# A change to a kernel

A Trainium2 kernel in raw Bass. Each change is traced through the code before it is run; then its result is given, and at the end why.

## The inputs

From the reference program:

~~~python
kernel_name = 'mk_prb_d1_jaxref_r8_f0496d'
_drawn_inputs = setup_inputs
def setup_inputs(seed: int=0):
    np.random.seed(seed)
    _w = jnp.asarray
    def _L0_attn_setup():
        import jax, jax.numpy as jnp
        import numpy as np
        import math
        NUM_HEADS = 16
        def get_slopes(n):
            def pow2(n):
                start = 2 ** (-2 ** (-(math.log2(n) - 3)))
                return [start * start ** i for i in range(n)]
            if math.log2(n).is_integer():
                return pow2(n)
            c = 2 ** math.floor(math.log2(n))
            return pow2(c) + get_slopes(2 * c)[0::2][:n - c]
        key = jax.random.key(seed)
        ks = jax.random.split(key, 5)
        B, T, C = (2, 256, 128)
        return {'x': jax.random.normal(ks[0], (B, T, C), dtype=jnp.float32), 'W_qkv': jax.random.normal(ks[1], (C, 3 * C), dtype=jnp.float32) * 0.02, 'b_qkv': jax.random.normal(ks[2], (3 * C,), dtype=jnp.float32) * 0.02, 'W_proj': jax.random.normal(ks[3], (C, C), dtype=jnp.float32) * 0.02, 'b_proj': jax.random.normal(ks[4], (C,), dtype=jnp.float32) * 0.02}
    _L0_attn_in = _L0_attn_setup()
    def _L0_ffn_setup():
        import jax, jax.numpy as jnp
        import numpy as np
        B, S, D_MODEL, D_FF, E, R, TOP_K = (4, 256, 128, 512, 8, 16, 2)
        key = jax.random.key(seed)
        ks = jax.random.split(key, 9)
        sd = 1.0 / np.sqrt(D_MODEL)
        return {'hidden_states': jax.random.normal(ks[0], (B, S, D_MODEL), jnp.float32), 'wi': jax.random.normal(ks[1], (D_FF, D_MODEL), jnp.float32) * sd, 'bi': jax.random.normal(ks[2], (D_FF,), jnp.float32) * 0.01, 'wo': jax.random.normal(ks[3], (D_MODEL, D_FF), jnp.float32) * (1.0 / np.sqrt(D_FF)), 'bo': jax.random.normal(ks[4], (D_MODEL,), jnp.float32) * 0.01, 'lora_A': jax.random.normal(ks[5], (E, R, D_MODEL), jnp.float32) * sd, 'lora_B': jax.random.normal(ks[6], (E, D_FF, R), jnp.float32) * 0.02, 'gate_w': jax.random.normal(ks[7], (E, D_MODEL), jnp.float32) * sd, 'gate_b': jax.random.normal(ks[8], (E,), jnp.float32) * 0.01}
    _L0_ffn_in = _L0_ffn_setup()
    _d = {'L0_attn_x': _L0_attn_in['x'], 'L0_attn_W_qkv': _L0_attn_in['W_qkv'], 'L0_attn_b_qkv': _L0_attn_in['b_qkv'], 'L0_attn_W_proj': _L0_attn_in['W_proj'], 'L0_attn_b_proj': _L0_attn_in['b_proj'], 'L0_ffn_wi': _L0_ffn_in['wi'], 'L0_ffn_bi': _L0_ffn_in['bi'], 'L0_ffn_wo': _L0_ffn_in['wo'], 'L0_ffn_bo': _L0_ffn_in['bo'], 'L0_ffn_lora_A': _L0_ffn_in['lora_A'], 'L0_ffn_lora_B': _L0_ffn_in['lora_B'], 'L0_ffn_gate_w': _L0_ffn_in['gate_w'], 'L0_ffn_gate_b': _L0_ffn_in['gate_b']}
    _x0 = _d['L0_attn_x']
    _d['L0_attn_x'] = jax.random.normal(jax.random.fold_in(jax.random.key(seed), 1), (4, 1024, 128), dtype=_x0.dtype)
    del _x0
    return _d
def setup_inputs(seed=0):
    import zlib
    import numpy as np
    out = dict(_drawn_inputs(seed))
    spreads = {}
    factors = {'L0_attn_W_qkv': 8.0,
     'L0_attn_b_qkv': 8.0,
     'L0_attn_W_proj': 8.0,
     'L0_attn_b_proj': 3.608,
     'L0_ffn_bi': 8.0,
     'L0_ffn_bo': 6.361,
     'L0_ffn_gate_b': 26.795}
    for name, (base, spread) in spreads.items():
        noise = np.random.default_rng([zlib.crc32(name.encode()), seed]).standard_normal(out[name].shape)
        drawn = base * np.exp(spread * noise) if base else spread * noise
        out[name] = jnp.asarray(drawn.astype(out[name].dtype))
    for name, factor in factors.items():
        out[name] = (out[name] * factor).astype(out[name].dtype)
    return out
~~~

## The kernel

This version passes the check below. Parts that the changes do not touch are left out, as marked.

~~~python
from contextlib import ExitStack
import numpy as np
import concourse.bass as bass
from concourse import mybir
F32 = mybir.dt.float32
BF16 = mybir.dt.bfloat16
ALU = mybir.AluOpType
ACT = mybir.ActivationFunctionType
AX_X = mybir.AxisListType.X
P = 128
B, T, C, H, D = 4, 1024, 128, 16, 8
E, R, F = 8, 16, 512
NT = T // P
TILES = B * NT
CT = 4
CHUNK = CT * P
CHUNKS = TILES // CT
PAIRS = H // 2
UNITS = B * PAIRS
COMBOS_Q = (0, 0, 1, 1, 0, 2)
COMBOS_K = (0, 1, 0, 1, 2, 0)
NC = len(COMBOS_Q)
QK = NC * D
MX = 3
BR = 12
MAIN = 2 * (QK + MX)
ALL = MAIN + 2 * BR
STEP = 32
RING = 3
PROBS = 8
LAG = 2
VP = 32
MAX_LINKS = 5
LOADS = 7
HALVES = 2 * NT * 2
EPS = 1e-5
SCALE = 1.0 / float(np.sqrt(D))
BV, BP, BO, GB = 0, C, 2 * C, 3 * C
BQ, BK, BI = 0, 1, 2
XV, XA, XG = 0, C, 2 * C
XW = 2 * C + E
FIRST_HALVES = [(v, a, j, h) for v, a in ((0, 0), (0, 1), (1, 0)) for j in range(NT) for h in range(2)]
FFN_STEPS = 3 * (F // P)
EARLY_HALVES = {CHUNKS - 2: [0] * 6 + [1] * (FFN_STEPS - 6) + [4] + [1] * CT,
                CHUNKS - 1: [1] * 2 + [2] * (FFN_STEPS - 2) + [4] + [2] * CT}
EARLY_SUM = sum(sum(v) for v in EARLY_HALVES.values())
def wait(eng, sem, value):
    if isinstance(value, int) and value <= 0:
        return
    eng.wait_ge(sem, value)
def chunks(body, eng, ends=1):
    for c in range(ends):
        body(c, c % 2)
    with eng.Fori(0, CHUNKS // 2 - ends) as t:
        for k in range(ends, ends + 2):
            body(t * 2 + k, k % 2)
    for c in range(CHUNKS - ends, CHUNKS):
        body(c, c % 2)
def build(nc, x, w_q, w_k, w_x, w_i, w_b, w_o, w_p, bias_rows, bias_cols, ident_in, iota_in,
          q_rows, k_rows, const_rows, factors, out):
    with ExitStack() as ctx:
        def sb(name, shape, dt=F32):
            return ctx.enter_context(nc.sbuf_tensor(name, shape, dt))
        def sem(name):
            return ctx.enter_context(nc.semaphore(name))
        q_parts = nc.dram_tensor("q_parts", (UNITS, 2, NC, D, T), BF16, kind="Internal").ap()
        k_parts = nc.dram_tensor("k_parts", (UNITS, 2, NC, D, T), BF16, kind="Internal").ap()
# ... lines 68 to 83 left out
        psum = ctx.enter_context(nc.psum_tensor("psum", [P, 8, 512], F32))
# ... lines 85 to 89 left out
        with ExitStack() as ph:
            def tmp(name, shape, dt=F32):
                return ph.enter_context(nc.sbuf_tensor(name, shape, dt))
# ... lines 93 to 121 left out
            W_LOADS = 11
            LN_STEPS = 6
            GROUPS = (slice(0, NT), slice(NT, TILES))
            def centre(dve, b):
                g = slice(b * NT, (b + 1) * NT)
                dve.wait_ge(s_x[b], 16)
                nc.vector.tensor_reduce(sums[:, g], acc[:, g, :], AX_X, ALU.add).then_inc(s_sum, 1)
                dve.wait_ge(s_sum, b + 1)
                nc.vector.tensor_scalar(mean[:, g], sums[:, g], 1.0 / C, None, ALU.mult).then_inc(s_mean, 1)
                dve.wait_ge(s_mean, b + 1)
                nc.vector.tensor_tensor(
                    xc[:, g, :], acc[:, g, :], mean[:, g].unsqueeze(2).to_broadcast([P, NT, C]),
                    ALU.subtract).then_inc(s_xc, 1)
            def square(act, b):
                act.wait_ge(s_xc, b + 1)
                for n in range(b * NT, (b + 1) * NT):
                    nc.scalar.activation(heads_out[:, n % NT, b * C:(b + 1) * C], xc[:, n, :], ACT.Square,
                                         accum_out=ssq[:, n:n + 1]).then_inc(s_ssq, 1)
            def variance(dve, k):
                g = GROUPS[k]
                dve.wait_ge(s_ssq, g.stop)
                nc.vector.tensor_scalar(var[:, g], ssq[:, g], 1.0 / C, EPS, ALU.mult, ALU.add).then_inc(s_chain, 1)
            def root_of(act, k):
                act.wait_ge(s_chain, LN_STEPS * k + 1)
                nc.scalar.activation(root[:, GROUPS[k]], var[:, GROUPS[k]], ACT.Sqrt).then_inc(s_root, 1)
            def refine(dve, k):
                g, done = GROUPS[k], LN_STEPS * k + 1
                dve.wait_ge(s_root, k + 1)
                nc.vector.reciprocal(rinv[:, g], root[:, g]).then_inc(s_chain, 1)
                dve.wait_ge(s_chain, done + 1)
                nc.vector.tensor_tensor(quo[:, g], var[:, g], rinv[:, g], ALU.mult).then_inc(s_chain, 1)
                dve.wait_ge(s_chain, done + 2)
                nc.vector.tensor_tensor(total[:, g], quo[:, g], root[:, g], ALU.add).then_inc(s_chain, 1)
                dve.wait_ge(s_chain, done + 3)
                nc.vector.tensor_scalar(root2[:, g], total[:, g], 0.5, None, ALU.mult).then_inc(s_chain, 1)
                dve.wait_ge(s_chain, done + 4)
                nc.vector.reciprocal(rstd[:, g], root2[:, g]).then_inc(s_chain, 1)
            def wait_norms(eng):
                eng.wait_ge(s_xc, B)
                eng.wait_ge(s_chain, LN_STEPS * len(GROUPS))
            def make_constants(dve):
                dve.wait_ge(s_w, 16 * W_LOADS)
                nc.vector.tensor_scalar(bqs[:, :], bcol[:, BQ:BQ + 1], SCALE, None, ALU.mult).then_inc(s_const, 1)
                nc.vector.tensor_copy(ident_b[:, :], ident[:, :]).then_inc(s_const, 1)
                nc.vector.tensor_scalar(bo2[:, :], brow[:, BO:BO + C], 2.0, None, ALU.mult).then_inc(s_const, 1)
            def wait_weights(eng):
                eng.wait_ge(s_w, 16 * W_LOADS)
            def wait_constants(eng):
                eng.wait_ge(s_const, 4)
            def blank_values(pool):
                nc.gpsimd.memset(v_stage[:, :, :, :, :], 0.0).then_inc(v_zero, 1)
                pool.wait_ge(v_zero, 1)
                nc.gpsimd.memset(v_stage[:, :, :, :, D:D + 1], 1.0).then_inc(v_zero, 1)
                nc.gpsimd.memset(m_pad[:, :], 0.0).then_inc(v_zero, 1)
                nc.gpsimd.memset(nought[:, :, :], 0.0).then_inc(v_zero, 1)
                pool.wait_ge(v_zero, 4)
# ... lines 178 to 186 left out
                def _(sp):
                    for b in range(B):
                        sp.dma_start(acc[:, b * NT:(b + 1) * NT, :], x_v[b]).then_inc(s_x[b], 16)
                    for dst, src in ((wq, w_q), (wk, w_k), (wx, w_x), (wi, w_i), (wb, w_b), (wp, w_p),
                                     (brow, bias_rows), (bcol, bias_cols), (ident, ident_in)):
                        sp.dma_start(dst[:, :], src).then_inc(s_w, 16)
                    sp.dma_start(wo[:, :, :], w_o).then_inc(s_w, 16)
                    sp.dma_start(iota[:, :, :], iota_in).then_inc(s_w, 16)
                @block.gpsimd
                def _(pool):
                    nc.gpsimd.memset(k_stage[:, :, :, :, :], 0.0).then_inc(k_blank, 1)
                @block.vector
                def _(dve):
                    nc.vector.memset(total[:, 0:1], 1.0).then_inc(s_const, 1)
                    centre(dve, 0)
                    variance(dve, 0)
                    refine(dve, 0)
                @block.scalar
                def _(act):
                    act.wait_ge(s_const, 1)
                    nc.scalar.activation(rinv[:, 0:1], total[:, 0:1], ACT.Sqrt)
                    square(act, 0)
                    root_of(act, 0)
# ... lines 210 to 215 left out
def number(t, v):
    return t * RING + v
def slot_of(v):
    return v % RING
def fill(t, v):
    return t + (v // RING + 1)
# ... lines 222 to 240 left out
    def products(a):
        return slice(a * QK, (a + 1) * QK)
    def most(a):
        return slice(2 * QK + a * MX, 2 * QK + (a + 1) * MX)
    def bias(a):
        return slice(MAIN + a * BR, MAIN + (a + 1) * BR)
    def stage_fixed(sp):
        sp.wait_ge(k_blank, 1)
        for slot in range(RING):
            for a in range(2):
                sp.dma_start(q_stage[bias(a), slot], q_bias).then_inc(fixed, 16)
                for form in range(2):
                    sp.dma_start(k_stage[most(a), slot, a, form], bits[0, 0:MX]).then_inc(fixed, 16)
# ... lines 254 to 269 left out
    def max_half(pe, t, v, a, j, h, bank):
        u, slot = number(t, v), slot_of(v)
        if j == 0 and a == 0 and h == 0:
            pe.wait_ge(staged[slot], fill(t, v) * (LOADS * 16))
        if isinstance(u, int) and u == 0 and a == 0 and j == 0 and h == 0:
            pe.wait_ge(fixed, 16 * RING * 6)
        for s0, s1, form, rows in regions_by_keys(j, h):
            ins = nc.tensor.matmul(
                psum[:, bank, s0 - h * 512:s1 - h * 512],
                q_stage[0:rows, slot, j * P:(j + 1) * P],
                k_stage[0:rows, slot, a, form, s0:s1], start=True, stop=True)
        ins.then_inc(half_ready, 1)
    def first_half(pe, v, a, j, h, bank):
        wait(pe, half_used, v * HALVES + (a * NT + j) * 2 + h - 1)
        max_half(pe, 0, v, a, j, h, bank + h)
    def reduce_half(dve, t, v, a, j, h, bank):
        u, slot = number(t, v), slot_of(v)
        dve.wait_ge(half_ready, u * HALVES + (a * NT + j) * 2 + h + 1)
        nc.vector.tensor_reduce(negmax[:, slot, a, j, h:h + 1], psum[:, bank, :], AX_X, ALU.max,
                                negate=True).then_inc(half_used, 1)
        if a == 1 and j == NT - 1 and h == 1:
            dve.wait_ge(half_used, (u + 1) * HALVES)
            wait(dve, m_chain, u * MAX_LINKS)
            nc.vector.tensor_tensor(m_min[:, :, :], negmax[:, slot, :, :, 0], negmax[:, slot, :, :, 1],
                                    ALU.min).then_inc(m_ready, 1)
    def stage_maxima(sp, t, v):
        u, slot = number(t, v), slot_of(v)
        wait(sp, mt_copied, u + 1)
        sp.dma_start(q_stage[2 * QK:MAIN, slot, :], m_rows[:, :]).then_inc(m_staged[slot], 16)
    def stage_values(pool, t, v):
        u, slot = number(t, v), slot_of(v)
        wait(pool, pv_done, (u - RING + 1) * NT)
        nc.gpsimd.tensor_copy(
            v_stage[:, slot, :, :, 0:D].rearrange("p n a d -> p (n a) d"),
            values[:, bass.ds(u, 1)].rearrange("p o n a d -> p (o n a) d")).then_inc(v_staged, 1)
# ... lines 305 to 307 left out
        def link(ins):
            ins.then_inc(m_chain, 1)
            k[0] += 1
            wait(pool, m_chain, u * MAX_LINKS + k[0])
# ... lines 312 to 318 left out
    def turn_maxima(pe, t, v, bank):
        u = number(t, v)
        pe.wait_ge(m_chain, (u + 1) * MAX_LINKS)
        nc.tensor.transpose(psum[:, bank].bitcast(BF16)[:, 0:P], m_pad[:, :],
                            ident_b[:, :]).then_inc(mt_ready, 1)
    def copy_maxima(act, t, v, bank):
        u = number(t, v)
        act.wait_ge(mt_ready, u + 1)
        if not (isinstance(t, int) and v == 0):
            act.wait_ge(m_staged[slot_of(v - 1)], fill(t, v - 1) * 16)
        nc.scalar.activation(m_rows[:, :], psum[:, bank].bitcast(BF16)[0:2 * 3 * NT, 0:P], ACT.Copy).then_inc(mt_copied, 1)
# ... lines 330 to 338 left out
def phase1(nc, ph, sem, psum, acc, values, brow, bcol, ident, xc, wq, wk, wx, wi, wb, wo, iota,
           bqs, bo2, rstd, norms, q_parts, k_parts, steps):
    def tmp(name, shape, dt=F32):
        return ph.enter_context(nc.sbuf_tensor(name, shape, dt))
# ... lines 343 to 354 left out
    swap = tmp("swap", [P, CT, E])
    rest = tmp("rest", [P, CT, E])
    shifted = tmp("shifted", [P, CT, E])
    expd = tmp("expd", [P, CT, E])
# ... lines 359 to 390 left out
    NF = F // P
    VX_BANKS = (3, 4, 0, 3)
    SWAPPED, SHIFTED = 12, 14
    PICK = 18
    def beyond(c):
        return isinstance(c, int) and c >= CHUNKS
    def early(c):
        return isinstance(c, int) and c in EARLY_HALVES
    with nc.Block() as block:
        @block.gpsimd
        def _(pool):
            def norm(c, par):
                wait(pool, xt_ready, c - 1)
                if isinstance(c, int) and c == NT // CT:
                    norms.wait(pool)
                nc.gpsimd.tensor_tensor(
                    xn[:, par], xc[:, bass.ds(c * CT, CT), :],
                    rstd[:, bass.ds(c * CT, CT)].unsqueeze(2).to_broadcast([P, CT, C]), ALU.mult).then_inc(xn_ready, 1)
            def residual(c):
                nc.gpsimd.tensor_tensor(
                    acc[:, bass.ds(c * CT, CT), :], acc[:, bass.ds(c * CT, CT), :],
                    brow[:, BP:BP + C].unsqueeze(1).to_broadcast([P, CT, C]), ALU.add).then_inc(res_ready, 1)
            def mask(c, par):
                wait(pool, vx_copied, (c + 1) * CT)
                wait(pool, pick, c * PICK + SWAPPED)
                wait(pool, mt_ready, 2 * c)
                for j, sel in enumerate((hot[:, 0], swap[:, :])):
                    nc.gpsimd.tensor_tensor(
                        masked[:, j].rearrange("p n (e r) -> p (n e) r", r=R),
                        xa[:, par].rearrange("p n (e r) -> p (n e) r", r=R),
                        sel.rearrange("p n e -> p (n e)").unsqueeze(2).to_broadcast([P, CT * E, R]),
                        ALU.mult).then_inc(mask_ready, 1)
            def hidden(c, fs):
                for f in fs:
                    wait(pool, in2_used, c * NF + f + 1)
                    if f == 0:
                        wait(pool, y_ready, c)
                    nc.gpsimd.tensor_tensor(hid[:, f], relu[:, f % 2, 0], relu[:, f % 2, 1],
                                            ALU.add).then_inc(hid_ready, 1)
# ... lines 430 to 434 left out
            def body(c, par):
                if not beyond(c + 2):
                    norm(c + 2, par)
                hidden(c, range(NF // 2))
                if not beyond(c + 1):
                    mask(c + 1, 1 - par)
                hidden(c, range(NF // 2, NF))
                residual(c)
# ... lines 443 to 447 left out
        def _(pe):
            def turn_x(c, par):
                pe.wait_ge(xn_ready, c + 1)
                wait(pe, xt_copied, c)
                wait(pe, vx_copied, (c - 1) * CT + 3)
                for n in range(CT):
                    last = nc.tensor.transpose(psum[:, 0, n * P:(n + 1) * P], xn[:, par, n], ident[:, :])
                last.then_inc(xt_ready, 1)
            def products(c, par):
                pe.wait_ge(xt_copied, c + 1)
                for j, w in enumerate((wq, wk)):
                    wait(pe, qk_copied, 2 * c + j - 1)
                    nc.tensor.matmul(psum[:, 1 + j, :], w[:, :], xnT[:, par], start=True, stop=True).then_inc(qk_ready, 1)
                if not (isinstance(c, int) and c < 2):
                    pe.wait_ge(mt_copied, 2 * c)
                for n in range(CT):
                    if n != 2:
                        wait(pe, vx_copied, c * CT + n // 3)
                    nc.tensor.matmul(psum[:, VX_BANKS[n], 0:XW], xnT[:, par, n * P:(n + 1) * P], wx[:, :],
                                     start=True, stop=True).then_inc(vx_ready, 1)
            def turn_masked(c):
                if isinstance(c, int) and c == 0:
                    pe.wait_ge(vx_copied, 2 * CT)
                for j in range(2):
                    pe.wait_ge(mask_ready, 2 * c + j + 1)
                    for n in range(CT):
                        last = nc.tensor.transpose(psum[:, 3 + j, n * P:(n + 1) * P], masked[:, j, n], ident[:, :])
                    last.then_inc(mt_ready, 1)
            halves = iter(FIRST_HALVES)
            taken = {c: iter(plan) for c, plan in EARLY_HALVES.items()}
            def maxima(c):
                if early(c):
                    for _ in range(next(taken[c])):
                        steps.first_half(pe, *next(halves), 0)
# ... lines 482 to 486 left out
                def first_expert(f):
                    wait(pe, in2_used, c * NF + f - 1)
                    fs = slice(f * P, (f + 1) * P)
                    nc.tensor.matmul(psum[:, 6 + f % 2, :], wi[:, fs], xnT[:, par], start=True, stop=False)
                    maxima(c)
                    nc.tensor.matmul(psum[:, 6 + f % 2, :], wb[:, fs], maskedT[:, 0], start=False,
                                     stop=True).then_inc(in_ready, 1)
                    maxima(c)
                def second_expert(f):
                    pe.wait_ge(in1_used, c * NF + f + 1)
                    fs = slice(f * P, (f + 1) * P)
                    nc.tensor.matmul(psum[:, 6 + f % 2, :], wb[:, fs], maskedT[:, 1], start=False, stop=True,
                                     skip_group_check=True).then_inc(in_ready, 1)
                    maxima(c)
# ... lines 501 to 505 left out
            def output(c):
                wait(pe, y_chain, 2 * c - 1)
                pe.wait_ge(hid_ready, (c + 1) * NF)
                for n in range(CT):
                    for f in range(NF):
                        last = nc.tensor.matmul(psum[:, 5, n * P:(n + 1) * P], hid[:, f, n * P:(n + 1) * P],
                                                wo[:, f], start=(f == 0), stop=(f == NF - 1))
                    maxima(c)
                last.then_inc(y_ready, 1)
# ... lines 515 to 519 left out
            def body(c, par):
                hidden(c, par)
                if not beyond(c + 2):
                    turn_x(c + 2, par)
                if not beyond(c + 1):
                    turn_masked(c + 1)
                if not beyond(c + 2):
                    products(c + 2, par)
                maxima(c)
                output(c)
# ... lines 530 to 534 left out
            def copy_x(c, par):
                act.wait_ge(xt_ready, c + 1)
                wait(act, in_ready, 2 * NF * (c - 1))
                nc.scalar.activation(xnT[:, par], psum[:, 0, :], ACT.Copy).then_inc(xt_copied, 1)
            def copy_qk(c, par):
                for j, (bias, scale) in enumerate(((bqs[:, :], SCALE), (bcol[:, BK:BK + 1], 1.0))):
                    act.wait_ge(qk_ready, 2 * c + j + 1)
                    wait(act, split, 10 * (c - 1) - 5 * (1 - j))
                    nc.scalar.activation(proj[:, par, j], psum[:, 1 + j, :], ACT.Identity, bias=bias,
                                         scale=scale).then_inc(qk_copied, 1)
            def gate(c):
                act.wait_ge(pick, c * PICK + SHIFTED)
                nc.scalar.activation(expd[:, :, :], shifted[:, :, :], ACT.Exp).then_inc(exps, 1)
                nc.scalar.activation(egap[:, :], gap[:, :], ACT.Exp).then_inc(exps, 1)
            def copy_masked(c):
                wait(act, in_ready, 2 * NF * c)
                for j in range(2):
                    act.wait_ge(mt_ready, 2 * c + j + 1)
                    nc.scalar.activation(maskedT[:, j], psum[:, 3 + j, :], ACT.Copy).then_inc(mt_copied, 1)
            def body(c, par):
                for f in range(0, NF, 2):
                    for k in range(2):
                        act.wait_ge(in_ready, 2 * (c * NF + f) + k + 1)
                        wait(act, hid_ready, c * NF + f + k - 1)
                        nc.scalar.activation(relu[:, k, 0], psum[:, 6 + k, :], ACT.Relu,
                                             bias=bcol[:, BI + f + k:BI + f + k + 1]).then_inc(in1_used, 1)
                    for k in range(2):
                        act.wait_ge(in_ready, 2 * (c * NF + f) + k + 3)
                        nc.scalar.activation(relu[:, k, 1], psum[:, 6 + k, :], ACT.Relu,
                                             bias=bcol[:, BI + f + k:BI + f + k + 1]).then_inc(in2_used, 1)
                    if f == 0 and not beyond(c + 1):
                        gate(c + 1)
                if not beyond(c + 2):
                    copy_x(c + 2, par)
                if not beyond(c + 1):
                    copy_masked(c + 1)
                if not beyond(c + 2):
                    copy_qk(c + 2, par)
            copy_x(0, 0)
            norms.square(act, 1)
            norms.wait_constants(act)
            copy_qk(0, 0)
            norms.square(act, 2)
            copy_x(1, 1)
            norms.square(act, 3)
            norms.root_of(act, 1)
            copy_masked(0)
            gate(0)
            copy_qk(1, 1)
            chunks(body, act, 2)
            steps.copy_maxima(act, 0, 0, 2)
        @block.vector
        def _(dve):
            def copy_products(c, par):
                for n in range(CT):
                    dve.wait_ge(vx_ready, c * CT + n + 1)
                    bank = psum[:, VX_BANKS[n]]
                    nc.vector.tensor_tensor(
                        values[:, bass.ds((c // 2) * PAIRS, PAIRS), bass.ds((c % 2) * CT + n, 1)].rearrange(
                            "p u o a d -> p (u o) (a d)"),
                        bank[:, XV:XV + C].rearrange("p (u w) -> p u w", u=PAIRS),
                        brow[:, BV:BV + C].rearrange("p (u w) -> p u w", u=PAIRS), ALU.add)
                    nc.vector.tensor_tensor(logit[:, par, n], bank[:, XG:XG + E], brow[:, GB:GB + E], ALU.add)
                    if n == 0:
                        wait(dve, mask_ready, 2 * c - 2)
                    nc.vector.tensor_copy(xa[:, par, n], bank[:, XA:XA + C]).then_inc(vx_copied, 1)
            def split_qk(c, par):
                for j in range(2):
                    dve.wait_ge(qk_copied, 2 * c + j + 1)
                    k0 = 2 * 5 * c + 5 * j
                    wait(dve, parts_out[j], 16 * NC * c)
                    nc.vector.tensor_copy(parts[:, j, 0], proj[:, par, j]).then_inc(split, 1)
                    dve.wait_ge(split, k0 + 1)
                    nc.vector.tensor_tensor(res[:, j, 0], proj[:, par, j], parts[:, j, 0], ALU.subtract).then_inc(split, 1)
                    dve.wait_ge(split, k0 + 2)
                    nc.vector.tensor_copy(parts[:, j, 1], res[:, j, 0]).then_inc(split, 1)
                    dve.wait_ge(split, k0 + 3)
                    nc.vector.tensor_tensor(res[:, j, 1], res[:, j, 0], parts[:, j, 1], ALU.subtract).then_inc(split, 1)
                    dve.wait_ge(split, k0 + 4)
                    nc.vector.tensor_copy(parts[:, j, 2], res[:, j, 1]).then_inc(split, 1)
            def wide(a):
                return a.unsqueeze(2).to_broadcast([P, CT, E])
            def linker(c, step):
                def link(ins):
                    ins.then_inc(pick, 1)
                    step[0] += 1
                    dve.wait_ge(pick, c * PICK + step[0])
                return link
            def choose(c, par):
                step = [0]
                link = linker(c, step)
                wait(dve, mask_ready, 2 * c)
                dve.wait_ge(vx_copied, CT * (c + 1))
                link(nc.vector.tensor_reduce(top[:, 0], logit[:, par], AX_X, ALU.max))
                source = logit[:, par]
                for j in range(2):
                    link(nc.vector.tensor_tensor(below[:, :, :], source, wide(top[:, j]), ALU.is_lt))
                    link(nc.vector.scalar_tensor_tensor(
                        cand[:, :, :].rearrange("p n e -> p (n e)"), below[:, :, :].rearrange("p n e -> p (n e)"),
                        float(E), iota[:, :, :].rearrange("p n e -> p (n e)"), ALU.mult, ALU.add))
                    link(nc.vector.tensor_reduce(first[:, j], cand[:, :, :], AX_X, ALU.min))
                    link(nc.vector.tensor_tensor(hot[:, j], iota[:, :, :], wide(first[:, j]), ALU.is_equal))
                    if j == 0:
                        link(nc.vector.scalar_tensor_tensor(
                            rest[:, :, :].rearrange("p n e -> p (n e)"), hot[:, 0].rearrange("p n e -> p (n e)"),
                            -3e38, logit[:, par].rearrange("p n e -> p (n e)"), ALU.mult, ALU.add))
                        link(nc.vector.tensor_reduce(top[:, 1], rest[:, :, :], AX_X, ALU.max))
                        source = rest[:, :, :]
                link(nc.vector.tensor_tensor(swap[:, :, :], hot[:, 1], hot[:, 0], ALU.subtract))
                assert step[0] == SWAPPED
                link(nc.vector.tensor_tensor(shifted[:, :, :], logit[:, par], wide(top[:, 0]), ALU.subtract))
                link(nc.vector.tensor_tensor(gap[:, :], top[:, 1], top[:, 0], ALU.subtract))
                assert step[0] == SHIFTED
            def gate_sum(c, par):
                step = [SHIFTED]
                link = linker(c, step)
                dve.wait_ge(exps, 2 * c + 2)
                wait(dve, y_chain, 2 * (c - 1))
                link(nc.vector.tensor_reduce(esum[:, :], expd[:, :, :], AX_X, ALU.add))
                link(nc.vector.reciprocal(einv[:, :], esum[:, :]))
                link(nc.vector.tensor_scalar(etop[:, :], egap[:, :], 1.0, None, ALU.add))
                link(nc.vector.tensor_tensor(vsum[:, par], etop[:, :], einv[:, :], ALU.mult))
                assert step[0] == PICK
            def add_output(c, par):
                wait(dve, y_chain, 2 * c)
                dve.wait_ge(y_ready, c + 1)
                nc.vector.tensor_tensor(outb[:, :, :], psum[:, 5, :].rearrange("p (n d) -> p n d", n=CT),
                                        bo2[:, :].unsqueeze(1).to_broadcast([P, CT, C]), ALU.add).then_inc(y_chain, 1)
                dve.wait_ge(y_chain, 2 * c + 1)
                dve.wait_ge(res_ready, c + 1)
                for n in range(CT):
                    tile = acc[:, bass.ds(c * CT + n, 1), :].rearrange("p o d -> p (o d)")
                    last = nc.vector.scalar_tensor_tensor(tile, outb[:, n], vsum[:, par, n:n + 1], tile,
                                                          ALU.mult, ALU.add)
                last.then_inc(y_chain, 1)
            norms.centre(dve, 1)
            norms.make_constants(dve)
            norms.wait_constants(dve)
            for b in range(2, B):
                norms.centre(dve, b)
            copy_products(0, 0)
            choose(0, 0)
            norms.variance(dve, 1)
            copy_products(1, 1)
            norms.refine(dve, 1)
            split_qk(0, 0)
            gate_sum(0, 0)
            choose(1, 1)
            split_qk(1, 1)
            halves = iter(FIRST_HALVES)
            def body(c, par):
                if early(c):
                    for _ in range(sum(EARLY_HALVES[c])):
                        half = next(halves)
                        steps.reduce_half(dve, 0, *half, half[-1])
                if not beyond(c + 1):
                    gate_sum(c + 1, 1 - par)
                if not beyond(c + 2):
                    copy_products(c + 2, par)
                    choose(c + 2, par)
                    split_qk(c + 2, par)
                add_output(c, par)
            chunks(body, dve, 2)
            dve.wait_ge(y_chain, 2 * CHUNKS)
        @block.sync
        def _(sp):
            def store(c):
                for j, (dst, combos) in enumerate(((q_parts, COMBOS_Q), (k_parts, COMBOS_K))):
                    view = dst.rearrange("(b u) a c d t -> b c (u a) d t", b=B)
                    sp.wait_ge(split, 10 * c + 5 * j + 5)
                    for m, part in enumerate(combos):
                        sp.dma_start(
                            view[bass.ds(c // 2, 1), m, :, :, bass.ds((c % 2) * CHUNK, CHUNK)].rearrange(
                                "o g d t -> (o g) d t"),
                            parts[:, j, part]).then_inc(parts_out[j], 16)
            steps.stage_fixed(sp)
            first = NT // CT
            for c in range(first):
                store(c)
            for j in range(2):
                sp.wait_ge(parts_out[j], 16 * NC * first)
            steps.stage(sp, 0, 0)
            steps.stage(sp, 0, 1)
            with sp.Fori(0, CHUNKS - first) as c:
                store(c + first)
            for j in range(2):
                sp.wait_ge(parts_out[j], 16 * NC * CHUNKS)
            steps.stage_maxima(sp, 0, 0)
def phase2(nc, sem, psum, values, heads_out, ident, ident_b, k_stage, q_stage, v_stage, factor,
           acc, wp, out, steps):
    with ExitStack() as ph:
        def tmp(name, shape, dt=F32):
            return ph.enter_context(nc.sbuf_tensor(name, shape, dt))
        probs = tmp("probs", [P, PROBS, 2, CHUNK])
        y_cols = tmp("y_cols", [P, CHUNK])
        y_turned = tmp("y_turned", [P, CT, 4, D + 1])
        y_inv = tmp("y_inv", [P, CT, 4])
        turned = tmp("turned", [P, 2, CHUNK])
        s_ready = sem("scores_in_psum")
        e_ready = sem("exponentials")
        d_ready = sem("diagonal_done")
        m_staged, v_staged, mt_copied = steps.m_staged, steps.v_staged, steps.mt_copied
        pv_done, yt_copied = steps.pv_done, steps.yt_copied
        y_done = sem("y_normalised")
        y_copied = sem("y_copied")
        yt_ready = sem("y_t_in_psum")
        y_inverse = sem("y_inverse")
        turn_ready = sem("heads_t_in_psum")
        turn_copied = sem("heads_t_copied")
        last_copied = sem("last_heads_t_copied")
        out_ready = sem("projection_in_psum")
        out_added = sem("projection_added")
        stored = sem("output_stored")
        EARLY = CHUNKS - NT // CT
        TURN_BANK = [4] * (EARLY + 1) + [0]
        OUT_BANK = [5] * (EARLY + 1) + [1]
        TILE_STEPS = 2 * NT
        y_ps = psum[:, 6]
        IN_TURN = (7, 4, 5)
        TURNS = HALVES + 2
        Y_STEP, MAX_STEP = 4, 6
        Y_TURN, M_TURN = 4 * (Y_STEP + 1), 4 * (MAX_STEP + 1) + 1
        LAST_TURN = (UNITS - 1 + Y_TURN) % len(IN_TURN)
        def bank_of(v, turn):
            return IN_TURN[(v + turn) % len(IN_TURN)]
        def half_turn(i, k):
            n = 4 * i + k
            return n + (n >= Y_TURN) + (n + 1 >= M_TURN)
        def half_of(t, v, i, k):
            j, h = 2 * (i % CT) + k // 2, k % 2
            if i < CT:
                return None if beyond(t, v + 1) else (t, v + 1, 1, j, h)
            return None if beyond(t, v + 2) else (t, v + 2, 0, j, h)
        def beyond(t, v):
            return isinstance(t, int) and v >= UNITS
        def final(t, v):
            return isinstance(t, int) and v == UNITS - 1
        def units(body, eng):
            body(0, 0)
            body(0, 1)
            with eng.Fori(0, (UNITS - 5) // RING) as t:
                for v in range(2, RING + 2):
                    body(t, v)
            for v in range(UNITS - 3, UNITS):
                body(0, v)
        def norm_y(eng, tensor_tensor, t, v):
            u = number(t, v)
            eng.wait_ge(y_inverse, u + 1)
            for a in range(2):
                tensor_tensor(
                    heads_out[:, :, bass.ds(u * 2 * D + a * D, D)].rearrange("p (c q) d -> p c q d", c=2),
                    y_turned[:, :, 2 * a:2 * a + 2, 0:D].rearrange("p q c d -> p c q d"),
                    y_inv[:, :, 2 * a:2 * a + 2].rearrange("p q c -> p c q").unsqueeze(3).to_broadcast(
                        [P, 2, CT, D]), ALU.mult).then_inc(y_done, 1)
        with nc.Block() as block:
            @block.sync
            def _(sp):
                def body(t, v):
                    if not beyond(t, v + 2):
                        steps.stage(sp, t, v + 2)
                    if not beyond(t, v + 1):
                        steps.stage_maxima(sp, t, v + 1)
                units(body, sp)
                for c in range(CHUNKS):
                    sp.wait_ge(out_added, c + 1)
                    sp.dma_start(out.rearrange("b (n p) d -> p (b n) d", p=P)[:, c * CT:(c + 1) * CT, :],
                                 acc[:, c * CT:(c + 1) * CT, :]).then_inc(stored, 16)
                sp.wait_ge(stored, 16 * CHUNKS)
            @block.gpsimd
            def _(pool):
                def body(t, v):
                    u, slot = number(t, v), slot_of(v)
                    for i in range(NT):
                        c = i // CT
                        wait(pool, e_ready, u * TILE_STEPS + 2 * i + c + 1)
                        tile = probs[:, (2 * i + c) % PROBS, :, (i % CT) * P:(i % CT + 1) * P]
                        nc.gpsimd.tensor_tensor(tile, tile, factor[:, slot], ALU.mult).then_inc(d_ready, 1)
                        if i == 1 and not beyond(t, v + 2):
                            steps.stage_values(pool, t, v + 2)
                        if i == NT // 2 and not beyond(t, v + 1):
                            steps.part_maxima(pool, t, v + 1)
                        if i == 5 and not (isinstance(t, int) and v == 0):
                            norm_y(pool, nc.gpsimd.tensor_tensor, t, v - 1)
                units(body, pool)
            @block.tensor
            def _(pe):
                def scores(t, v, i, c, a):
                    u, slot = number(t, v), slot_of(v)
                    n = 2 * i + c
                    if n == 0 and a == 0:
                        pe.wait_ge(m_staged[slot], fill(t, v) * 16)
                    if a == 0:
                        wait(pe, e_ready, u * TILE_STEPS + n - 1)
                    for t0, t1, form, rows in regions_by_queries(i, c):
                        ins = nc.tensor.matmul(
                            psum[:, 2 * c + a, t0 - c * 512:t1 - c * 512],
                            k_stage[0:rows, slot, a, form, i * P:(i + 1) * P],
                            q_stage[0:rows, slot, t0:t1], start=True, stop=True)
                    if a == 1:
                        ins.then_inc(s_ready, 1)
                def weigh(t, v, i):
                    u, slot = number(t, v), slot_of(v)
                    if i == 0:
                        pe.wait_ge(v_staged, u + 1)
                        wait(pe, y_copied, u)
                    pe.wait_ge(e_ready, u * TILE_STEPS + 2 * i + 2)
                    pe.wait_ge(d_ready, u * NT + i + 1)
                    for a in range(2):
                        for c in range(2):
                            g = 32 * (2 * a + c)
                            ins = nc.tensor.matmul(y_ps[g:g + VP, :], v_stage[:, slot, i, a, :],
                                                   probs[:, (2 * i + c) % PROBS, a, :],
                                                   start=(i == 0), stop=(i == NT - 1))
                    ins.then_inc(pv_done, 1)
                def wait_turn(t, v, turn):
                    u = number(t, v)
                    halves = turn - (turn > Y_TURN) - (turn > M_TURN)
                    prev, pu = turn - len(IN_TURN), u
                    if prev < 0:
                        prev, pu = prev + TURNS, u - 1
                    last = isinstance(u, int) and pu * TURNS + prev >= (UNITS - 2) * TURNS + half_turn(CT, 0)
                    if isinstance(u, int) and (last or pu < 0 or (pu == 0 and prev == Y_TURN)):
                        wait(pe, steps.half_used, min(UNITS * HALVES, HALVES * (u + 1) + 16 + max(halves - 2, 0)))
                        wait(pe, yt_copied, u if turn > Y_TURN else u - 1)
                        wait(pe, mt_copied, min(UNITS, u + 2 if turn > M_TURN else u + 1))
                    elif prev == Y_TURN:
                        wait(pe, yt_copied, pu)
                    elif prev == M_TURN:
                        wait(pe, mt_copied, pu + 2)
                    else:
                        n = prev - (prev > Y_TURN) - (prev > M_TURN)
                        wait(pe, steps.half_used, HALVES * (pu + 1) + 16 + n + 1)
                def turn_y(t, v, bank):
                    u = number(t, v)
                    pe.wait_ge(y_copied, u + 1)
                    for q in range(CT):
                        ins = nc.tensor.transpose(psum[:, bank, q * P:(q + 1) * P], y_cols[:, q * P:(q + 1) * P],
                                                  ident[:, :])
                    ins.then_inc(yt_ready, 1)
                def turn_heads(c):
                    batch = c * CT // NT
                    pe.wait_ge(y_done, 2 * PAIRS * (batch + 1))
                    wait(pe, turn_copied, min(c, EARLY))
                    if c == 0:
                        pe.wait_ge(steps.half_used, UNITS * HALVES)
                        pe.wait_ge(mt_copied, UNITS)
                        pe.wait_ge(yt_copied, UNITS - 2)
                    for n in range(CT):
                        ins = nc.tensor.transpose(psum[:, TURN_BANK[c], n * P:(n + 1) * P],
                                                  heads_out[:, c * CT % NT + n, batch * C:(batch + 1) * C],
                                                  ident[:, :])
                    ins.then_inc(turn_ready, 1)
                def project(c):
                    if c == CHUNKS - 1:
                        pe.wait_ge(last_copied, 1)
                    else:
                        pe.wait_ge(turn_copied, c + 1)
                    wait(pe, out_added, min(c, EARLY))
                    for n in range(CT):
                        ins = nc.tensor.matmul(psum[:, OUT_BANK[c], n * P:(n + 1) * P],
                                               turned[:, c % 2, n * P:(n + 1) * P], wp[:, :], start=True, stop=True)
                    ins.then_inc(out_ready, 1)
                rest = FIRST_HALVES[EARLY_SUM:]
                for half in rest:
                    steps.first_half(pe, *half, 4)
                def body(t, v):
                    start = isinstance(t, int) and v == 0
                    for i in range(NT):
                        def max_part(k):
                            half = half_of(t, v, i, k)
                            if half is not None:
                                wait_turn(t, v, half_turn(i, k))
                                steps.max_half(pe, *half, bank_of(v, half_turn(i, k)))
                        max_part(0)
                        if i >= LAG:
                            weigh(t, v, i - LAG)
                        elif not start:
                            weigh(t, v - 1, NT + i - LAG)
                        max_part(1)
                        scores(t, v, i, 0, 0)
                        scores(t, v, i, 0, 1)
                        max_part(2)
                        scores(t, v, i, 1, 0)
                        scores(t, v, i, 1, 1)
                        max_part(3)
                        if i == Y_STEP and not start:
                            wait_turn(t, v, Y_TURN)
                            turn_y(t, v - 1, bank_of(v, Y_TURN))
                        if i == MAX_STEP and not beyond(t, v + 1):
                            wait_turn(t, v, M_TURN)
                            steps.turn_maxima(pe, t, v + 1, bank_of(v, M_TURN))
                        if final(t, v):
                            if 1 <= i <= EARLY:
                                project(i - 1)
                            if i < EARLY:
                                turn_heads(i)
                units(body, pe)
                for i in range(NT - LAG, NT):
                    weigh(0, UNITS - 1, i)
                pe.wait_ge(yt_copied, UNITS - 1)
                turn_y(0, UNITS - 1, IN_TURN[LAST_TURN])
                turn_heads(EARLY)
                turn_heads(EARLY + 1)
                project(EARLY)
                project(EARLY + 1)
            @block.scalar
            def _(act):
                def copy_y(t, v):
                    u = number(t, v)
                    act.wait_ge(pv_done, (u + 1) * NT)
                    wait(act, yt_ready, u)
                    nc.scalar.activation(y_cols[:, :], y_ps, ACT.Copy).then_inc(y_copied, 1)
                def copy_yt(t, v, bank):
                    u = number(t, v)
                    act.wait_ge(yt_ready, u + 1)
                    wait(act, y_done, 2 * u)
                    nc.scalar.activation(y_turned[:, :, :, :].rearrange("p q g w -> p (q g) w"),
                                         psum[:, bank].rearrange("p (g w) -> p g w", w=VP)[:, :, 0:D + 1],
                                         ACT.Copy).then_inc(yt_copied, 1)
                def body(t, v):
                    u = number(t, v)
                    for i in range(NT):
                        for c in range(2):
                            n = 2 * i + c
                            act.wait_ge(s_ready, u * TILE_STEPS + n + 1)
                            wait(act, pv_done, u * NT + i + 1 - PROBS // 2)
                            nc.scalar.activation(
                                probs[:, n % PROBS], psum[:, 2 * c:2 * c + 2, :], ACT.Exp).then_inc(e_ready, 1)
                            if n == 1 and not (isinstance(t, int) and v == 0):
                                copy_y(t, v - 1)
                        if i == Y_STEP and not (isinstance(t, int) and v == 0):
                            copy_yt(t, v - 1, bank_of(v, Y_TURN))
                        if i == MAX_STEP and not beyond(t, v + 1):
                            steps.copy_maxima(act, t, v + 1, bank_of(v, M_TURN))
                units(body, act)
                copy_y(0, UNITS - 1)
                copy_yt(0, UNITS - 1, IN_TURN[LAST_TURN])
                act.wait_ge(turn_ready, EARLY + 1)
                nc.scalar.activation(turned[:, EARLY % 2], psum[:, TURN_BANK[EARLY]], ACT.Copy).then_inc(turn_copied, 1)
            @block.vector
            def _(dve):
                def invert_sums(t, v):
                    u = number(t, v)
                    wait(dve, y_done, 2 * u)
                    dve.wait_ge(yt_copied, u + 1)
                    nc.vector.reciprocal(y_inv[:, :, :], y_turned[:, :, :, D]).then_inc(y_inverse, 1)
                def copy_turned(c):
                    dve.wait_ge(turn_ready, c + 1)
                    wait(dve, out_ready, c - 1)
                    nc.vector.tensor_copy(turned[:, c % 2], psum[:, TURN_BANK[c]]).then_inc(
                        last_copied if c == CHUNKS - 1 else turn_copied, 1)
                def add_projection(c):
                    dve.wait_ge(out_ready, c + 1)
                    tiles = acc[:, c * CT:(c + 1) * CT, :].rearrange("p n d -> p (n d)")
                    nc.vector.tensor_tensor(tiles, psum[:, OUT_BANK[c]], tiles, ALU.add).then_inc(out_added, 1)
                for half in FIRST_HALVES[EARLY_SUM:]:
                    steps.reduce_half(dve, 0, *half, 4 + half[-1])
                def body(t, v):
                    for i in range(NT):
                        for k in range(4):
                            if half_of(t, v, i, k) is not None:
                                steps.reduce_half(dve, *half_of(t, v, i, k), bank_of(v, half_turn(i, k)))
                        if i == 5 and not (isinstance(t, int) and v == 0):
                            invert_sums(t, v - 1)
                        if final(t, v):
                            if 1 <= i <= EARLY:
                                add_projection(i - 1)
                            if i < EARLY:
                                copy_turned(i)
                units(body, dve)
                invert_sums(0, UNITS - 1)
                norm_y(dve, nc.vector.tensor_tensor, 0, UNITS - 1)
                copy_turned(EARLY + 1)
                add_projection(EARLY)
                add_projection(EARLY + 1)
def regions_by_keys(j, h):
    lo, hi = h * 512, h * 512 + 512
    spans = ((0, j * P, 1, ALL), (j * P, (j + 1) * P, 0, ALL), ((j + 1) * P, T, 0, MAIN))
    return [(max(lo, s0), min(hi, s1), form, rows) for s0, s1, form, rows in spans if max(lo, s0) < min(hi, s1)]
def regions_by_queries(i, c):
    lo, hi = c * 512, c * 512 + 512
    spans = ((0, i * P, 0, MAIN), (i * P, (i + 1) * P, 0, ALL), ((i + 1) * P, T, 1, ALL))
    return [(max(lo, t0), min(hi, t1), form, rows) for t0, t1, form, rows in spans if max(lo, t0) < min(hi, t1)]
def rounded(v):
    bits = np.asarray(v, np.float32).view(np.uint32)
    return ((bits + 0x7FFF + ((bits >> 16) & 1)) & 0xFFFF0000).astype(np.uint32).view(np.float32)
def constants():
    def parts3(v):
        v = np.asarray(v, np.float32)
        a = rounded(v)
        b = rounded(v - a)
        return a, b, rounded(v - a - b)
    def bits(v):
        return (rounded(v).view(np.uint32) >> 16).astype(np.uint16)
    start = 2.0 ** (-2.0 ** (-(np.log2(H) - 3)))
    slopes = np.array([start * start ** i for i in range(H)]).astype(np.float32)
    pos = np.arange(T)
    lane = pos % P
    steps = range(1, P // STEP)
    q_rows = np.zeros((BR, T), np.float32)
    for m in steps:
        q_rows[m - 1] = lane >= m * STEP
    q_rows[3:6] = 1.0
    q_rows[6:9] = lane
    q_rows[9:12] = (pos // P - NT // 2) * P
    k_rows = np.zeros((H, BR, 2, T), np.float32)
    factors = np.zeros((P, H, P), np.float32)
    s_l, t_l = np.arange(P)[:, None], np.arange(P)[None, :]
    for h in range(H):
        step = rounded(slopes[h:h + 1] * np.float32(STEP))[0]
        for m in steps:
            k_rows[h, m - 1, 0] = np.where(lane < m * STEP, -step, 0.0)
        k_rows[h, 3:6, 1] = parts3(slopes[h] * (pos - T // 2).astype(np.float32))
        for p, part in enumerate(parts3(slopes[h:h + 1])):
            k_rows[h, 6 + p, 1] = -part[0]
            k_rows[h, 9 + p, 1] = -part[0]
        stairs = sum(((s_l < m * STEP) & (t_l >= m * STEP)).astype(np.float64) for m in steps)
        factors[:, h] = np.exp(float(slopes[h]) * np.minimum(s_l - t_l, 0) + float(step) * stairs)
    const_rows = np.stack([np.ones((2 * MX, T), np.float32), np.zeros((2 * MX, T), np.float32)])
    return dict(ident_in=np.eye(P, dtype=np.float32),
                iota_in=np.ascontiguousarray(np.broadcast_to(np.arange(E, dtype=np.float32), (P, CT, E))),
                q_rows=bits(q_rows), k_rows=bits(k_rows).reshape(PAIRS, 2, BR, 2, T),
                const_rows=bits(const_rows),
                factors=factors.reshape(P, PAIRS, 2, P).transpose(1, 0, 2, 3))
def kernel(L0_attn_x, L0_attn_W_qkv, L0_attn_b_qkv, L0_attn_W_proj, L0_attn_b_proj, L0_ffn_wi, L0_ffn_bi,
           L0_ffn_wo, L0_ffn_bo, L0_ffn_lora_A, L0_ffn_lora_B, L0_ffn_gate_w, L0_ffn_gate_b):
    import concourse.bacc as _bacc
    from concourse.bass_utils import run_bass_kernel_spmd as _run
    w_qkv, b_qkv = np.asarray(L0_attn_W_qkv), np.asarray(L0_attn_b_qkv)
    row = np.concatenate([b_qkv[2 * C:], np.asarray(L0_attn_b_proj), np.asarray(L0_ffn_bo),
                          np.asarray(L0_ffn_gate_b)])
    laid = dict(
        x=np.asarray(L0_attn_x),
        w_q=w_qkv[:, 0:C], w_k=w_qkv[:, C:2 * C],
        w_x=np.concatenate([w_qkv[:, 2 * C:], np.asarray(L0_ffn_lora_A).reshape(E * R, C).T,
                            np.asarray(L0_ffn_gate_w).T], axis=1),
        w_i=np.asarray(L0_ffn_wi).T,
        w_b=np.asarray(L0_ffn_lora_B).transpose(0, 2, 1).reshape(E * R, F),
        w_o=np.asarray(L0_ffn_wo).T.reshape(F // P, P, C).transpose(1, 0, 2),
        w_p=np.asarray(L0_attn_W_proj),
        bias_rows=np.broadcast_to(row, (P, row.shape[0])),
        bias_cols=np.concatenate([b_qkv[0:2 * C].reshape(2, C).T, np.asarray(L0_ffn_bi).reshape(F // P, P).T], axis=1),
    )
    laid.update(constants())
    nc = _bacc.Bacc("TRN2", target_bir_lowering=False, num_devices=1)
    arrays, args = {}, {}
    for name, a in laid.items():
        a = np.ascontiguousarray(a)
        arrays[f"in_{name}"] = a
        args[name] = nc.dram_tensor(f"in_{name}", a.shape, mybir.dt.from_np(a.dtype), kind="ExternalInput").ap()
    args["out"] = nc.dram_tensor("out", (B, T, C), F32, kind="ExternalOutput").ap()
    build(nc, **args)
    r = _run(nc, [arrays], core_ids=[0])
    return r.results[0]["out"]
~~~

## The check

Each version is built for the chip and then run in the instruction-level simulator with its race detector on. The run must end, and the outputs must be finite and agree with the reference within bounds. A version can fail by a data race, a semaphore race, a deadlock, NaN or inf, wrong values, a read of memory that it has not written, or a refusal by the build. The simulator fills memory that was never written with NaN and refuses most reads of bytes that still belong to an earlier tile. The race detector takes semaphore waits and drains, with what follows from them, as order. Queue order serves between TensorE's matmuls and transposes, except in the row-tile case below; on another engine it does not order a compute instruction's write after an earlier compute instruction's read, whatever the distance. It also counts as data races, when nothing orders them, two engines on one PSUM bank and 32-partition quadrant, reads included; two matmuls from different row tiles of one tiling mode into one bank and quadrant; and two Pool instructions in which different Q7 cores both read or both write the same 16 partitions, the cores being counted from each operand's start partition. A wait on an engine's compute instruction covers its earlier compute instructions. Most reads of SBUF or PSUM bytes last written under another tensor's name are refused, padding included.

## Change 1, to the kernel above

~~~diff
--- before.py
+++ after.py
@@ -752,7 +752,7 @@
         y_ps = psum[:, 6]
         IN_TURN = (7, 4, 5)
         TURNS = HALVES + 2
-        Y_STEP, MAX_STEP = 4, 6
+        Y_STEP, MAX_STEP = 3, 6
         Y_TURN, M_TURN = 4 * (Y_STEP + 1), 4 * (MAX_STEP + 1) + 1
         LAST_TURN = (UNITS - 1 + Y_TURN) % len(IN_TURN)
         def bank_of(v, turn):
~~~

### Trace

1. One hunk: `Y_STEP, MAX_STEP = 4, 6` becomes `3, 6`. It changes `Y_TURN` from 20 to 16 and leaves `M_TURN` at 29. It also changes `half_turn`, `LAST_TURN`, `bank_of(v, Y_TURN)`, the branches of `wait_turn`, the step at which PE runs `turn_y`, and the step at which ACT runs `copy_yt`. PSUM banks 7, 4, 5 and semaphores `yt_ready`, `yt_copied`, `half_used` are touched.

2. Numbering. HALVES = 2*8*2 = 32, TURNS = 34. Half n=15 (i=3, k=3) takes turn 15, `turn_y` follows at turn 16, and n=16 takes 17. n=27 takes 28, M takes 29, n=28 takes 28+1+1 = 30. The turns run 0 to 33 without a gap, and since 34%3 = 1 the rotation carries over into the next unit.

3. First trip, u=0. `turn_y` is skipped. Turn 19 (i=4, k=2) has prev=16=`Y_TURN` and pu=0, so the special branch waits for `half_used` 32+16+16 = 64. That is the 48 first halves plus n=0..15 of unit 0, all issued earlier, and turn 13, the bank's earlier user, is included. Closed.

4. Middle trip, u=10. Y turn 16 has prev=13 and waits for `half_used` 32*11+16+14 = 382; half n=13 is number 48+320+13, so its count is 382. Turn 19 waits for `yt_copied` 10, which ACT supplies in this unit after exp n=7.

5. Can the earlier step deadlock? `turn_y` needs `y_copied` u. `copy_y` stands after exp n=1 and needs `pv_done` u*8, given by `weigh` 7 at PE i=1. PE already waits for `y_copied` at `weigh` 0, at i=2. `copy_yt` needs `y_done` 2*(u-1), from `norm_y` at i=5 of the previous unit. Every supplier precedes its waiter.

6. Unit 30. The `last` threshold is 30*34+`half_turn(4, 0)` = 30*34+17. Halves n=0..15 exist there and turn 16 is the Y turn, so 17 is the first absent half. M turn 29 waits for `half_used` 1024, `yt_copied` 30, `mt_copied` 31; all three are reachable.

7. Unit 31, the last. Which bank does its Y turn take? `(31 + 16) % 3` = 47%3 = 2, so `IN_TURN[2]` = 5. With 20 it was 51%3 = 0, bank 7. In this unit, with EARLY = 8-2 = 6, PE also runs `project(i - 1)` into `OUT_BANK` = 5 for i=1..6 and `turn_heads(i)` into `TURN_BANK` = 4 for i=0..5. Bank 7 was outside both; bank 5 is the projection bank.

8. What does PE know at that point? At i=2 `project(1)` waits for `turn_copied` 2 and `out_added` 1, then writes bank 5. `turn_heads(2)` waits for `turn_copied` 2. At i=3 come `weigh`, `scores`, then `wait_turn`: `half_used` 1024, `yt_copied` 30, `mt_copied` 32; then `y_copied` 31. No wait names `out_added` 2, which `add_projection(1)` raises after DVE reads bank 5. Could it follow indirectly? `y_copied`, `e_ready` and `d_ready` come from ACT and Pool, whose waits in this unit up to here rest on PE scores and weighs and on an earlier `turn_y` of PE; `turn_copied` 2 is raised by DVE before `add_projection(1)`. So the `turn_y` write and the DVE read of bank 5 are unordered, over all partitions.

9. Directly after it at i=3, `project(2)` writes bank 5 after `turn_copied` 3 and `out_added` 2, neither of which involves `yt_copied` 31. ACT's `copy_yt(0, 30, 5)` reads bank 5 after `yt_ready` 31. PE write and ACT read are unordered too, so projection data can replace the turned heads. The Trainium skill's PSUM page states that two engines on one bank and quadrant at once raise a collision and are not arbitrated.

10. Tail. `LAST_TURN` = 47%3 = 2, again bank 5. `turn_y(0, 31, 5)` waits for `yt_copied` 31 only; `project(5)` at i=6 filled bank 5 and its DVE read `add_projection(5)` raises `out_added` 6, not waited for until `project(EARLY)`. This is a third unordered pair.

11. Weighing: the general numbering and waits adapt, no hang appears, and no shape changes. The last unit's Y turn lands in the output bank without the needed `out_added` or `yt_copied` waits. The missing order exists on every schedule, so the forecast is a data race on PSUM bank 5; wrong values could follow from it but come behind.

Verdict before the run: it fails with a data race (chance of passing: 3 in 100).

### Result

The version failed with a data race.

~~~text
PsumBankConflict: PSUM bank conflict (core 0): PE WRITE(psum) and the earlier DVE READ(psum) both use PSUM bank 5, partitions 0-31, and nothing orders them: the earlier instruction is DVE instruction #1478 and engine PE is only synchronized with DVE instructions through #1477.
Prior Instruction I-6483 : DVE TensorTensor wait:S[projection_in_psum]>=2 out=[dt.float32@acc_set+512:[[4096, 128], [1, 512]]] in=[dt.float32@psum_set+2560:[[4096, 128], [1, 512]], dt.float32@acc_set+512:[[4096, 128], [1, 512]]] op=AluOpType.add  update:S[projection_added]++1
Current Instruction I-5007 :  PE Matmult wait:S[y_copied]>=31 out=[dt.float32@psum_set+2560:[[4096, 128], [1, 128]]] in=[dt.float32@ident_set:[[128, 128], [1, 128]], dt.float32@y_cols_set:[[512, 128], [1, 128]]] start_tensor_calc=True stop_tensor_calc=True is_transpose=True tile_size=(128, 128) tile_position=(0, 0) 
~~~

## Trying a fix

Steps 7 and 8 found it: PE's `turn_y` write after `y_copied` 31 meets DVE's bank 5 read in `add_projection(1)`, `projection_in_psum` 2. A repair must separate these uses; moving `OUT_BANK` to freed bank 7 also cures steps 9 and 10 without extra waits.

~~~diff
--- before.py
+++ after.py
@@ -748,5 +748,5 @@
         EARLY = CHUNKS - NT // CT
         TURN_BANK = [4] * (EARLY + 1) + [0]
-        OUT_BANK = [5] * (EARLY + 1) + [1]
+        OUT_BANK = [7] * (EARLY + 1) + [1]
         TILE_STEPS = 2 * NT
         y_ps = psum[:, 6]
~~~

Units 30 and 31 now have bank 5 for their turned heads alone, while projections 0 to 6 use bank 7. Before `project(0)`, `turn_heads(0)` waits for `half_used` 1024, `mt_copied` 32 and `yt_copied` 30, which cover every earlier user of bank 7. No count or space changes. The remaining risk is a fault of the earlier Y turn in the general units that this race hid; the recounted waits there hold. Chance of passing: 93 in 100.

The patched version passed the check.

The pass confirms that bank 7 keeps projections 0 to 6 clear of both last Y turns; the patched version was not run on a chip. It cures the fault, adds no wait and keeps `Y_STEP` = 3. The forecast's "bank 5 for their turned heads alone" is wrong as worded: `turn_heads` uses banks 4 and 0. Bank 5 takes `turn_y` for units 30 and 31 and, earlier, maxima halves and the turn of unit 31's maxima, which PE runs in the body of unit 30.

## Why change 1 failed

The deciding rule is in the message and in the Trainium skill's PSUM page: two engines on one bank and quadrant need an order. Before the change, `Y_TURN` = 20 gave bank 7, outside `OUT_BANK` and `TURN_BANK`, so `wait_turn` needed no `out_added`. A chip would be exposed whenever the accesses overlap, and an early transpose could also replace the projection before the add reads it (not run).

The trace in hindsight. The forecast before the failing run was right, and steps 7 and 8 decided it by naming bank 5 and the unordered read. Step 10 is false where it says `turn_y(0, 31, 5)` "waits for `yt_copied` 31 only": `turn_y` itself also waits for `y_copied` 32. That wait comes from ACT after the weighs and does not order `add_projection(5)`, so the step's conclusion stands.

The result confirms the pair of step 8. The further pairs of steps 9 and 10 are not reported on their own. The patched version has neither, because its last two Y turns keep bank 5 while projections 0 to 6 go to bank 7.

To carry over. When a change moves a slot in a rotation of PSUM banks, recompute the bank in the last unit and the tail. Compare it with banks that the epilogue uses by fixed number, since the rotation's waits may not name the epilogue's semaphores.
